# A change to a kernel

A Trainium2 kernel in raw Bass. Each change is traced through the code before it is run; then its result is given, and at the end why.

## The inputs

From the reference program:

~~~python
kernel_name = 'mk_decoder_postln_d4_seqx_r4_945b3a'
~~~

The reference program's inputs, by name, type and shape:

~~~text
x: float32 [16, 128, 256]
ctx_1024: float32 [16, 128, 256]
L0_attn_qkv_w: float32 [256, 768]
L0_attn_qkv_b: float32 [768]
L0_attn_out_w: float32 [256, 256]
L0_attn_out_b: float32 [256]
L0_attn_proj: float32 [16, 16, 64]
L0_xattn_Wq: float32 [256, 256]
L0_xattn_Wk: float32 [256, 256]
L0_xattn_Wv: float32 [256, 256]
L0_ffn_ln1_w: float32 [256]
L0_ffn_ln1_b: float32 [256]
L0_ffn_in_proj_w: float32 [768, 256]
L0_ffn_in_proj_b: float32 [768]
L0_ffn_out_proj_w: float32 [256, 256]
L0_ffn_out_proj_b: float32 [256]
L0_ffn_ln2_w: float32 [256]
L0_ffn_ln2_b: float32 [256]
L0_ffn_router_w: float32 [8, 256]
L0_ffn_w1: float32 [8, 256, 512]
L0_ffn_w2: float32 [8, 512, 256]
L1_attn_norm_w: float32 [256]
L1_attn_Wq: float32 [256, 256]
L1_attn_Wk: float32 [256, 128]
L1_attn_Wv: float32 [256, 128]
L1_attn_Wo: float32 [256, 256]
L1_attn_gate: float32 []
L1_attn_log_temperature: float32 []
L1_xattn_w: float32 [1, 1, 256]
L1_xattn_u: float32 [1, 1, 256]
L1_ffn_wr: float32 [256]
L1_ffn_br: float32 []
L1_ffn_W1: float32 [8, 256, 1024]
L1_ffn_b1: float32 [8, 1024]
L1_ffn_W2: float32 [8, 1024, 256]
L1_ffn_b2: float32 [8, 256]
L2_attn_qkv_w: float32 [256, 768]
L2_attn_c1: float32 []
L2_attn_c2: float32 []
L2_attn_conv1_w: float32 [4, 1, 3]
L2_attn_gn_g: float32 [4]
L2_attn_gn_b: float32 [4]
L2_attn_conv2_w: float32 [1, 4, 3]
L2_attn_conv2_b: float32 [1]
L2_attn_ch_w1: float32 [256, 64]
L2_attn_ch_b1: float32 [64]
L2_attn_ch_w2: float32 [64, 256]
L2_attn_ch_b2: float32 [256]
L2_attn_proj_w: float32 [256, 256]
L2_attn_proj_b: float32 [256]
L2_xattn_Wq: float32 [256, 256]
L2_xattn_bq: float32 [256]
L2_xattn_Wk: float32 [256, 256]
L2_xattn_bk: float32 [256]
L2_xattn_Wv: float32 [256, 256]
L2_xattn_bv: float32 [256]
L2_xattn_Wo: float32 [256, 256]
L2_xattn_bo: float32 [256]
L2_ffn_router_w: float32 [8, 256]
L2_ffn_router_bias: float32 [8]
L2_ffn_sw1: float32 [256, 512]
L2_ffn_sw3: float32 [256, 512]
L2_ffn_sw2: float32 [512, 256]
L2_ffn_ew1: float32 [8, 256, 256]
L2_ffn_ew2: float32 [8, 256, 256]
L3_attn_in_proj_w: float32 [1024, 256]
L3_attn_conv_w: float32 [512, 1, 4]
L3_attn_conv_b: float32 [512]
L3_attn_x_proj_w: float32 [544, 512]
L3_attn_dt_proj_w: float32 [512, 512]
L3_attn_dt_proj_b: float32 [512]
L3_attn_A_log: float32 [512, 16]
L3_attn_D: float32 [512]
L3_attn_out_proj_w: float32 [256, 512]
L3_ffn_k0: bool [512, 1024]
L3_ffn_k1: bool [1024, 1024]
L3_ffn_k2: bool [1024, 256]
L3_ffn_s0: float32 []
L3_ffn_s1: float32 []
L3_ffn_s2: float32 []
~~~

## The kernel

This version passes the check below. Parts that the changes do not touch are left out, as marked.

~~~python
from contextlib import ExitStack
import concourse.bass as bass
from concourse import mybir
F32 = mybir.dt.float32
BF16 = mybir.dt.bfloat16
I32 = mybir.dt.int32
U8 = mybir.dt.uint8
ALU = mybir.AluOpType
ACT = mybir.ActivationFunctionType
AX_X = mybir.AxisListType.X
P = 128
NB = 4
# ... lines 13 to 19 left out
EPS = 1e-5
# ... lines 21 to 23 left out
GROUPS = 4
# ... lines 25 to 31 left out
    def __init__(self, eng, sem):
        self.eng, self.sem, self.n = eng, sem, 0
# ... lines 34 to 41 left out
class Net:
    def __init__(self, nc, cx, params, cols, consts):
        self.nc, self.cx, self.params, self.cols = nc, cx, params, cols
# ... lines 45 to 52 left out
        self.var = sb("ln_var_eps", [P, NB])
        self.rvar = sb("ln_inverse_var", [P, NB])
        self.rstd = sb("ln_rstd", [P, NB])
# ... lines 56 to 65 left out
        self.before = sb("earlier_expert", [P, EXPERTS * EXPERTS])
# ... lines 67 to 71 left out
        self.w_room = [sb(f"weights{i}", [P, n]) for i, n in enumerate(cols["room"])]
# ... lines 73 to 83 left out
    def scratch(self, sub):
        return lambda name, shape, dt=F32: sub.enter_context(
            self.nc.sbuf_tensor(f"{self.stage}{self.group}_{name}", shape, dt))
    def signals(self, n):
        assert n <= 46
        return self.pool[:n]
# ... lines 90 to 94 left out
        room, at = PLACES[sub]
# ... lines 96 to 104 left out
def transposes(pe, net, src, banks, done, src_ready=None, before=0):
# ... lines 106 to 127 left out
    def __init__(self, net, signals, banks=(0, 1)):
        self.net, self.banks = net, banks
        self.var_ready, self.rstd_ready, self.x_ready, self.xT_in_psum = signals
    def run_dve(self, dve, chain, add, g=0):
        net, nc = self.net, self.net.nc
# ... lines 133 to 148 left out
        net, nc = self.net, self.net.nc
# ... lines 150 to 157 left out
        net = self.net
# ... lines 159 to 164 left out
    at = net.table_loads % 8
# ... lines 166 to 172 left out
def inverse_root_dve(net, chain, out, of, room):
    nc = net.nc
    chain(nc.vector.tensor_scalar(out.bitcast(I32), of.bitcast(I32), 1, None, ALU.logical_shift_right))
    chain(nc.vector.tensor_scalar(out.bitcast(I32), out.bitcast(I32), -1.0, FIRST_GUESS, ALU.mult, ALU.add))
    for _ in range(3):
        chain(nc.vector.tensor_tensor(room, out, out, ALU.mult))
        chain(nc.vector.scalar_tensor_tensor(out=room, in0=room, scalar=-0.5, in1=of, op0=ALU.mult, op1=ALU.mult))
        chain(nc.vector.scalar_tensor_tensor(out=out, in0=room, scalar=1.5, in1=out, op0=ALU.add, op1=ALU.mult))
class Norms:
    def __init__(self, net, sb, name, rstd_ready):
        self.net, self.rstd_ready = net, rstd_ready
        self.stats, self.mv = sb(name + "_stats", [P, SEQUENCES, 6]), sb(name + "_mean_var", [P, SEQUENCES, 2])
        self.var, self.rstd, self.room = (sb(name + n, [P, SEQUENCES]) for n in ("_var", "_rstd", "_room"))
    def take(self, chain, n, src):
        chain.step(self.net.nc.vector.bn_stats(self.stats[:, n, :], src))
    def root(self, chain, g):
        nc, of = self.net.nc, slice(NB * g, NB * (g + 1))
# ... lines 190 to 200 left out
class Heads16:
    SIDE = (5, 6, 7)
    STEPS = SEQUENCES + 5
    def __init__(self, net, sub, signals, masked, scale, first, pieces, by_act, steps=STEPS):
        self.STEPS = steps
        self.net, self.masked, self.scale, self.first, self.pieces = net, masked, scale, first, pieces
# ... lines 207 to 230 left out
    def run_pool(self):
        nc, more = self.net.nc, self.values[1]
        nc.gpsimd.memset(more[:, :, :, DH], 1.0).then_inc(self.ones_ready, 1)
        nc.gpsimd.memset(more[:, :, :, DH + 1:SLOT], 0.0).then_inc(self.ones_ready, 1)
# ... lines 235 to 254 left out
        net, done = self.net, 0
# ... lines 256 to 310 left out
    def run_act(self, act, take, rest=None):
# ... lines 312 to 335 left out
    def run_dve(self, dve, chain, take, rest, between=None):
        net, nc = self.net, self.net.nc
# ... lines 338 to 374 left out
    first = [("v", 0, 0), ("v", 0, 1)] if k == 0 else []
# ... lines 376 to 379 left out
FIRST_PIECES = [(kind, 0, m) for kind in "kq" for m in range(4)]
# ... lines 381 to 401 left out
    kind, of = (("x", g - 2), ("c", g - 1), ("y", g - 1), ("", -1))[b]
# ... lines 403 to 407 left out
    def __init__(self, net, sb):
        self.net = net
        self.decay, self.bonus = sb("decay", [P, FT]), sb("bonus", [P, FT])
        self.decays = sb("decays", [P, FT, NB * PAD])
        self.ek, self.ekv = sb("exp_k", [P, NB, PAD]), sb("exp_k_v", [P, NB, PAD])
        self.scans = sb("scans", [P, 4, NB, PAD])
        self.out = sb("quotient", [P, T])
# ... lines 415 to 462 left out
        mult = self.decays[:, n % FT, :]
# ... lines 464 to 473 left out
        nc, f, at = self.net.nc, n % FT, n - self.units[0]
# ... lines 475 to 502 left out
    def __init__(self, net, banks, signals, order, by_act):
        self.net, self.banks, self.by_act = net, banks, by_act
        self.filled, self.taken_act, self.taken_dve = signals
        self.number = {p: n for n, p in enumerate(order)}
        self.act_upto, self.dve_upto = [], []
        for p in order:
            self.act_upto.append((self.act_upto or [0])[-1] + by_act(p))
            self.dve_upto.append((self.dve_upto or [0])[-1] + (not by_act(p)))
# ... lines 511 to 524 left out
def l0_attn(net, prefetch):
# ... lines 526 to 531 left out
    STEPS = 2 * PAIRS + 7
# ... lines 533 to 538 left out
        of = (("x", (k - 8) // 2), ("y", (k - 4) // 2)) if k % 2 == 0 else (("v", k // 2 + 1), ("c", (k - 3) // 2))
# ... lines 540 to 826 left out
                def take(src, kind, g, i):
                    if kind == "k":
                        return nc.scalar.activation(heads.kT[g % 2][:, i, :], src, ACT.Relu,
                                                    bias=w["one_rows"][:, 0:1])
                    return nc.scalar.activation(heads.qT[g % 2][:, i, :], src, ACT.Relu)
# ... lines 832 to 838 left out
                def take(src, kind, g, i):
                    return nc.vector.tensor_scalar(heads.v_heads(g, i),
                                                   src.rearrange("p (b h d) -> p b h d", b=2, h=NH),
                                                   0.0, None, ALU.max)
# ... lines 843 to 884 left out
        first = [("h", 0, 0), ("h", 0, 1)] + FIRST_PIECES + [("h", 1, 0), ("h", 1, 1)]
# ... lines 886 to 892 left out
        before, after = Norms(net, sb, "h", h_root), Norms(net, sb, "x", rstd_ready)
# ... lines 894 to 942 left out
                def take(src, kind, g, i):
                    if kind == "k":
                        return nc.scalar.activation(heads.kT[g % 2][:, i, :], src, ACT.Identity,
                                                    bias=w["bk"][:, i:i + 1])
                    if kind == "q":
                        return nc.scalar.activation(heads.qT[g % 2][:, i, :], src, ACT.Identity,
                                                    bias=w["bq"][:, i:i + 1])
                    if kind == "c":
                        return nc.scalar.copy(cT[:, 0, :], src)
                    ln = "ln1" if kind == "h" else "ln2"
                    return nc.scalar.activation(net.xT_all[:, g, 0, :], src, ACT.Identity,
                                                scale=w[ln + "_w"][:, 0:1], bias=w[ln + "_b"][:, 0:1])
# ... lines 955 to 1094 left out
class Routing:
    def __init__(self, net, sb, name, top_k):
        self.net, self.top_k, self.cols = net, top_k, EXPERT_COLS[name]
        self.tiles = tile_count(top_k)
        wide = [P, SEQUENCES, EXPERTS]
        self.mask = sb("chosen_mask", wide, BF16)
        self.sofar = sb("chosen_so_far", [P, SEQUENCES + 1, EXPERTS], BF16)
        self.rank, self.gates, self.picked = (sb(n, wide) for n in ("slots", "gates", "picked"))
        self.slot = [sb(f"slot{k}", [P, SEQUENCES]) for k in range(top_k)]
        self.slot_no = [sb(f"slot_number{k}", [P, SEQUENCES], I32) for k in range(top_k)]
        self.weight = [sb(f"slot_gate{k}", [P, SEQUENCES]) for k in range(top_k)]
        self.counts, self.need, self.upto, self.part = (sb(n, [P, EXPERTS]) for n in (
            "counts", "tiles_needed", "tiles_up_to", "part"))
        self.whole = sb("whole_tiles", [P, EXPERTS], I32)
        self.past = [sb(f"past{i}", [P, self.tiles, EXPERTS], BF16) for i in range(2)]
        self.expert, self.first, self.row = (sb(n, [P, self.tiles]) for n in ("tile_expert", "tile_first", "tile_row"))
        self.table = sb("tile_table", [P, 2, self.tiles], I32)
        self.scattered = net.scattered
        self.rows_moved = net.rows_moved
        net.rows_moved += top_k
# ... lines 1115 to 1145 left out
        tt = nc.vector.tensor_tensor
# ... lines 1147 to 1160 left out
        tt = nc.vector.tensor_tensor
# ... lines 1162 to 1167 left out
    def table_dve(self, chain):
        net, nc = self.net, self.net.nc
        tt, ts = nc.vector.tensor_tensor, nc.vector.tensor_scalar
# ... lines 1171 to 1192 left out
        net, nc = self.net, self.net.nc
# ... lines 1194 to 1201 left out
class Sparse:
    XT, HIDDEN, OUT = (0, 1), (2, 3, 4, 7), (5, 6)
    def __init__(self, net, sub, name, signals, routing, n_hidden, func, rooms, scale=None, bias=False):
        top_k = routing.top_k
        self.net, self.name, self.top_k, self.n, self.func = net, name, top_k, n_hidden, func
        self.rooms, self.x_rooms, self.scale, self.bias = rooms, min(rooms, 4), scale, bias
        self.tiles = tile_count(top_k)
        (self.xT_in_psum, self.xT_ready, self.hidden_in_psum, self.hidden_ready, self.out_in_psum,
         self.out_ready) = signals[4:10]
        self.stored, self.x_loaded, self.w_loaded = signals[10:12], signals[12:16], signals[16:16 + rooms]
        self.scattered, self.gathered = net.scattered, net.gathered
        self.rows_moved = routing.rows_moved
        self.cols = EXPERT_COLS[name]
        self.slot_no, self.weight, self.table = routing.slot_no, routing.weight, routing.table
        sb = net.scratch(sub)
        self.xt = [sb(f"tile_x{i}", [P, 2, D]) for i in range(self.x_rooms)]
        room = sb("tile_weights", [P, max(rooms * self.cols, top_k * SEQUENCES * D)])
        self.w = [room[:, i * self.cols:(i + 1) * self.cols] for i in range(rooms)]
        self.rows = [tiles(room[:, k * SEQUENCES * D:(k + 1) * SEQUENCES * D], SEQUENCES) for k in range(top_k)]
        self.xT = [sb(f"tile_xT{i}", [P, FT, TILE]) for i in range(2)]
        self.hidden = [sb(f"hidden{i}", [P, n_hidden, TILE]) for i in range(2)]
        self.y = [sb(f"tile_y{i}", [P, 2, D]) for i in range(2)]
# ... lines 1224 to 1228 left out
        at = 2 * self.n * D + m
        return self.w[t % self.rooms][:, at:at + 1]
    def b2(self, t):
        at = 2 * self.n * D + self.n
# ... lines 1233 to 1235 left out
    def run_sp(self, sp, prefetch, at_tile={}):
        net = self.net
# ... lines 1238 to 1245 left out
        def load_w(t):
# ... lines 1247 to 1251 left out
            sp.dma_start(self.w[t % self.rooms],
                         net.params[self.name + "_experts"][:, bass.ds(at, self.cols)]).then_inc(
# ... lines 1254 to 1256 left out
        sp.wait_ge(self.scattered, 16 * SEQUENCES * (self.rows_moved + self.top_k))
# ... lines 1258 to 1272 left out
            engine.wait_ge(self.stored[i], 16 * ((self.tiles + 1 - i) // 2))
# ... lines 1274 to 1279 stand in the diff
                    self.rows[k][:, b, :], None, net.slots_dram,
                    bass.IndirectOffsetOnAxis(ap=self.slot_no[k][:, b:b + 1], axis=0)).then_inc(
                        self.gathered[b // NB], 16)
    def run_pe(self, pe):
        net, units = self.net, self.n // 2
        per_xT = 1 if self.scale is None else 2
# ... lines 1286 to 1324 left out
        net, units = self.net, self.n // 2
# ... lines 1326 to 1339 left out
    def run_dve(self, dve):
        net, nc = self.net, self.net.nc
# ... lines 1342 to 1354 left out
        for t in range(self.tiles):
# ... lines 1356 to 1365 left out
                ins = nc.vector.tensor_copy(self.y[t % 2][:], bank)
# ... lines 1367 to 1373 stand in the diff
                return nc.vector.tensor_tensor(net.r[:, b, :], base[:, n, :], self.rows[0][:, n, :], ALU.add)
            chain(nc.vector.scalar_tensor_tensor(
                out=net.r[:, b, :], in0=self.rows[0][:, n, :], scalar=self.weight[0][:, n:n + 1],
                in1=base[:, n, :], op0=ALU.mult, op1=ALU.add))
            return nc.vector.scalar_tensor_tensor(
                out=net.r[:, b, :], in0=self.rows[1][:, n, :], scalar=self.weight[1][:, n:n + 1],
# ... lines 1380 to 1398 stand in the diff
        take(out)
PLACES_IN_BLOCK = P // SEQUENCES
class Homes:
    def __init__(self, net):
        self.net = net
        room = net.ctx_room[1][:].rearrange("p b d -> p (b d)")
        self.slot_no = [room[:, k * SEQUENCES:(k + 1) * SEQUENCES].bitcast(I32) for k in range(2)]
        self.weight = [room[:, k * SEQUENCES:(k + 1) * SEQUENCES] for k in range(2, 4)]
        at = 4 * SEQUENCES
        self.pick_seq = room[:, at:at + SEQUENCES]
        self.keep_place = room[:, at + SEQUENCES:at + SEQUENCES + PLACES_IN_BLOCK]
        self.spread = [room[:, P * (k + 1):P * (k + 2)] for k in range(4)]
        self.numbers = room[:, 5 * P:5 * P + 2 * SEQUENCES]
# ... lines 1412 to 1435 left out
def l0_ffn_experts(net, prefetch):
    nc = net.nc
    w = net.weights("l0_ffn_experts")
    with ExitStack() as sub:
        dve_steps, spread_ready, brought = net.signals(40)[37:]
        experts = Sparse(net, sub, "l0_ffn_experts", net.signals(25), net.routing, 4, ACT.Gelu, rooms=4,
                         scale=(w["ln2_w"], w["ln2_b"]))
        homes, route = Homes(net), net.routing
# ... lines 1444 to 1447 left out
        with nc.Block() as block:
# ... lines 1449 to 1462 left out
            def _(dve):
                chain = Chain(dve, dve_steps)
                homes.spread_dve(chain, [a[:] for a in route.slot + route.weight], spread_ready)
                homes.take_dve(dve, chain, BROUGHT, brought)
                nc.vector.engine_nop().then_inc(dve_steps, 1)
                experts.run_dve(dve)
    net.homes = homes
# ... lines 1470 to 1477 stand in the diff
        self.stats = sb("turn_stats", [P, rounds, 4 * NB, 6])
        self.mv = sb("turn_mean_var", [P, rounds, 4 * NB, 2])
# ... lines 1480 to 1490 stand in the diff
    def roots(self, chain, i):
# ... lines 1492 to 1513 stand in the diff
    def scale(self, i, kind, b):
        return self.rstd[:, self.ORDER.index(i), kind.start + b:kind.start + b + 1]
    def bias(self, i, kind, b):
        return self.shift[:, self.ORDER.index(i), kind.start + b:kind.start + b + 1]
def l1_attn(net, prefetch):
# ... lines 1519 to 1521 left out
    with ExitStack() as sub:
# ... lines 1523 to 1525 left out
        length, inverse, room = (sb(n, [P, NB, 6]) for n in ("square_sum", "inverse_length", "root_room"))
# ... lines 1527 to 1536 left out
        (hT_in_psum, hT_ready, qkv_in_psum, squares_ready, reduced, v_ready, ones_ready, unit_ready, unitT_in_psum,
         unitT_ready, scores_ready, max_ready, neg_ready, negT_in_psum, negT_ready, shifted_ready, exp_ready,
         sums_ready, context_ready, cT_in_psum, cT_ready, y_ready, r_ready, rstd_ready, x1_ready, gate_ready,
         wkv_in_psum, gated, added, x2_ready, temp_ready, dve_steps, *wkv_loaded) = net.signals(36)
# ... lines 1541 to 1547 stand in the diff
        route.begin(route_signals)
        keys, octave, fl, above = (sb(n, [P, SEQUENCES]) for n in ("keys", "octave", "floor", "above"))
        whole = sb("whole", [P, SEQUENCES], I32)
        ROUNDS, COUNT = (slice(0, 4), slice(4, 8), slice(8, 16)), 7
        turns = Turns(net, sb, rstd_ready)
# ... lines 1553 to 1555 left out
        def x_of(g):
            return net.x_all[:, NB * g:NB * (g + 1), :]
        with nc.Block() as block:
# ... lines 1559 to 1567 left out
            def _(pe):
                pe.wait_ge(net.ready["l1_attn"], 16)
                def turn_x(g):
                    pe.wait_ge(arrived, NB * (g + 1))
                    if g == 1:
                        pe.wait_ge(v_ready, NB)
# ... lines 1574 to 1598 left out
                def four(u, lhs_tile, rhs_tile, mask, done, shift):
# ... lines 1600 to 1610 left out
                    for a in range(4):
                        b, i = 2 * u + a // 2, a % 2
                        for j in range(2):
                            rows = slice(HD * j, HD * (j + 1))
# ... lines 1615 to 1633 left out
                def sums(g):
# ... lines 1635 to 1637 left out
                    pe.wait_ge(v_ready, NB * following)
# ... lines 1639 to 1697 left out
            def _(act):
                def take_x(g):
                    for f in range(FT):
                        act.wait_ge(hT_in_psum, 2 * g + f + 1)
# ... lines 1702 to 1720 stand in the diff
                        nc.scalar.copy(qkT[:, k, :], net.banks[UNIT_T[k]][:]).then_inc(unitT_ready, 1)
                def exponential(g):
                    if g:
                        act.wait_ge(sums_ready, NB * g)
                    for u in range(2):
                        for j in range(2):
                            act.wait_ge(shifted_ready, 4 * g + 2 * u + j + 1)
                            nc.scalar.activation(
                                probs[:, j, 2 * u:2 * u + 2, :, :].rearrange("p b i q -> p (b i q)"),
                                net.banks[SCORES[u][j]][:], ACT.Exp, scale=temp[:, 0:1]).then_inc(exp_ready, 1)
                def take_context(g):
                    if g:
                        act.wait_ge(y_ready, NB * g)
                    for f in range(FT):
                        act.wait_ge(cT_in_psum, 2 * g + f + 1)
                        nc.scalar.activation(contextT[:, f, :], net.banks[CT[f]][:], ACT.Copy,
                                             scale=w["gate"][:, 0:1]).then_inc(cT_ready, 1)
                def normalise(g, i, kind, done):
                    turns.wait(act, i)
                    for b in range(NB):
                        nc.scalar.activation(x_of(g)[:, b, :], x_of(g)[:, b, :], ACT.Identity,
                                             scale=turns.scale(i, kind, b),
                                             bias=turns.bias(i, kind, b)).then_inc(done, 1)
                def sigmoid(g):
# ... lines 1745 to 1747 left out
                    nc.scalar.activation(gate[:], x_of(g), ACT.Sigmoid).then_inc(gate_ready, 1)
                def arrive(g):
                    normalise(g, turns.round_of_new(g), turns.NEW, arrived)
                act.wait_ge(net.ready["l1_attn"], 16)
# ... lines 1752 to 1761 stand in the diff
                        take_x(g + 1)
                        take_qkv(g + 1)
                    exponential(g)
                    if g:
                        normalise(g - 1, g, turns.LN1, x1_ready)
                    if g + 1 < GROUPS:
                        take_unit(g + 1)
                    take_context(g)
                    if g:
# ... lines 1771 to 1778 stand in the diff
                normalise(GROUPS - 1, GROUPS + 1, turns.LN2, x2_ready)
            @block.vector
            def _(dve):
                chain = Chain(dve, dve_steps)
                tt, ts, stt = nc.vector.tensor_tensor, nc.vector.tensor_scalar, nc.vector.scalar_tensor_tensor
                def arrive(g):
                    dve.wait_ge(net.x_back[1][g], 16)
                    for b in range(NB):
# ... lines 1787 to 1796 stand in the diff
                        nc.vector.reduce_sum(length[:, b, :], squares[:, b, :, :], AX_X).then_inc(reduced, 1)
                    dve.wait_ge(reduced, NB * (g + 1))
# ... lines 1799 to 1805 stand in the diff
                    for b in range(NB):
                        dve.wait_ge(v_ready, NB * g + b + 1)
# ... lines 1808 to 1810 left out
                def maxima(g):
# ... lines 1812 to 1821 left out
                    ts(mx[:], mx[:], -1.0, None, ALU.mult).then_inc(neg_ready, 1)
# ... lines 1823 to 1843 left out
                def second(g):
# ... lines 1845 to 1851 left out
                    tt(x_of(g), x_of(g), gate[:], ALU.add).then_inc(added, 1)
# ... lines 1853 to 1859 left out
                def choose(i):
# ... lines 1861 to 1868 left out
                    chain(ts(down, down, float(ROWS), None, ALU.mult))
# ... lines 1870 to 1876 left out
                    route.slots_dve(chain, ROUNDS[i])
# ... lines 1878 to 1891 stand in the diff
                        second(g - 2)
                    if g:
                        residual(g - 1)
# ... lines 1895 to 1904 stand in the diff
                        keys_of(0)
# ... lines 1906 to 1910 left out
                turns.roots(chain, GROUPS)
# ... lines 1912 to 1914 left out
                turns.roots(chain, GROUPS + 1)
# ... lines 1916 to 1921 left out
            @block.gpsimd
# ... lines 1923 to 1929 stand in the diff
    net.end_sublayer()
# ... lines 1931 to 1965 left out
def l2_attn(net, prefetch):
# ... lines 1967 to 1971 left out
    with ExitStack() as sub:
# ... lines 1973 to 1978 left out
        rows_in = sb("rows", [CT_, P + 2])
# ... lines 1980 to 1986 left out
        mean = sb("feature_sums", [P, FT, NB])
# ... lines 1988 to 1998 left out
        with nc.Block() as block:
# ... lines 2000 to 2062 left out
            def _(dve):
                chain = Chain(dve, dve_steps)
                tt, ts, stt = nc.vector.tensor_tensor, nc.vector.tensor_scalar, nc.vector.scalar_tensor_tensor
# ... lines 2066 to 2155 left out
def l2_xattn(net, prefetch):
# ... lines 2157 to 2159 left out
    with ExitStack() as sub:
# ... lines 2161 to 2168 left out
        with nc.Block() as block:
# ... lines 2170 to 2204 left out
                def take(src, kind, g, i):
                    if kind == "k":
                        return nc.scalar.activation(heads.kT[g % 2][:, i, :], src, ACT.Identity,
                                                    bias=w["bk"][:, i:i + 1])
                    if kind == "q":
                        return nc.scalar.activation(heads.qT[g % 2][:, i, :], src, ACT.Identity,
                                                    bias=w["bq"][:, i:i + 1])
                    return nc.scalar.copy(cT[:, 0, :] if kind == "c" else net.xT_all[:, g, 0, :], src)
                heads.run_act(act, take)
            @block.vector
            def _(dve):
                chain = Chain(dve, dve_steps)
                dve.wait_ge(net.ready["l2_xattn"], 16)
                def take(src, kind, g, i):
                    if kind == "v":
                        bias = w["bv"].rearrange("p (h d) -> p h d", h=NH).unsqueeze(1)
                        return nc.vector.tensor_tensor(heads.v_heads(g, i),
                                                       src.rearrange("p (b h d) -> p b h d", b=2, h=NH),
                                                       bias.broadcast_to([P, 2, NH, DH]), ALU.add)
                    if kind == "y":
                        dve.wait_ge(xb_ready, g + 1)
                        x = x_all[:, NB * g + 2 * i:NB * g + 2 * i + 2, :]
                        return nc.vector.tensor_tensor(x, x, src.rearrange("p (b d) -> p b d", b=2), ALU.add)
                    return nc.vector.tensor_copy(cT[:, 1, :] if kind == "c" else net.xT_all[:, g, 1, :], src)
# ... lines 2229 to 2251 left out
def kept_for_arrival(net):
    room = net.ctx_room[0][:].rearrange("p b d -> p (b d)")
    at = [room[:, k * SEQUENCES:(k + 1) * SEQUENCES] for k in range(4)]
    return [a.bitcast(I32) for a in at[0:2]], at[2:4]
def l2_ffn(net, prefetch):
# ... lines 2257 to 2259 left out
    with ExitStack() as sub:
# ... lines 2261 to 2268 left out
        gates, every = route.gates, slice(0, SEQUENCES)
# ... lines 2270 to 2279 left out
        with nc.Block() as block:
# ... lines 2281 to 2336 left out
            def _(dve):
                chain = Chain(dve, dve_steps)
                tt, ts = nc.vector.tensor_tensor, nc.vector.tensor_scalar
# ... lines 2340 to 2392 left out
DI, STATES, TAPS = 512, 16, 4
# ... lines 2394 to 2413 left out
class StepWeights:
    BANKS = (2, 3, 4, 7)
    def __init__(self, net, signals):
        self.net, (self.in_psum, self.steps) = net, signals
        room, at = PLACES["l3_attn"]
        w = {}
        for name, n in net.cols["l3_attn"]:
            w[name] = net.w_room[room][:, at:at + n]
            at += n
        self.rank, self.dt = tiles(w["w_rank"], DT_), tiles(w["w_dt"], DT_)
        self.taps = w["w_dt"].rearrange("p (m n) -> p m n", m=DT_ * TAPS)
        self.conv_w = w["conv_w"]
# ... lines 2426 to 2432 left out
    def run_act(self, act):
        net = self.net
# ... lines 2435 to 2437 left out
        for k in range(DT_ * TAPS):
            net.nc.scalar.activation(self.taps[:, k, :], net.ident[:], ACT.Copy,
                                     scale=self.conv_w[:, k:k + 1]).then_inc(self.steps, 1)
        act.wait_ge(self.steps, DT_ + DT_ * TAPS)
def l3_attn(net, prefetch):
# ... lines 2443 to 2448 left out
    with ExitStack() as sub:
# ... lines 2450 to 2473 left out
        arrived = net.signals(39)[38]
        weights_of_step = StepWeights(net, net.signals(41)[39:])
        base = tiles(net.xT_all[:].rearrange("p g f t -> p (g f t)"), SEQUENCES)
        def rows_of(k, n):
# ... lines 2478 to 2484 stand in the diff
            return ap.rearrange("p (b t) -> p b t", b=NB)
        def x_of(g):
            return net.x_all[:, g * NB:(g + 1) * NB, :]
        def gate_by_z(engine, wait, g, m):
            wait(z_ready, g + 1)
            wait(y_taken, DT_ * (g + 1))
            engine.tensor_tensor(u[g % 3][:, m, :], u[g % 3][:, m, :], zs[:, m, :], ALU.mult).then_inc(yz_ready, 1)
        def normalise(engine, wait, g, b):
            wait(rstd_ready, g + 1)
            engine.tensor_scalar(x_of(g)[:, b, :], net.r[:, b, :], net.mv[:, b, 0:1], net.rstd[:, b:b + 1],
# ... lines 2495 to 2497 left out
        with nc.Block() as block:
# ... lines 2499 to 2613 left out
            def _(act):
# ... lines 2615 to 2678 left out
                def decay(n):
                    g, half_, s = n // UNITS, n % UNITS // STATES, n % STATES
                    for j in range(2):
# ... lines 2682 to 2685 left out
                        nc.scalar.activation(by_seq(net.banks[DECAY[j]][:])[:, :, 1:],
                                             by_seq(dt[:, m, :])[:, :, 1:], ACT.Exp,
                                             scale=a[:, m * STATES + s:m * STATES + s + 1]).then_inc(decay_ready, 1)
# ... lines 2689 to 2763 left out
            def _(dve):
                chain = Chain(dve, dve_steps)
                tt, ts, stt = nc.vector.tensor_tensor, nc.vector.tensor_scalar, nc.vector.scalar_tensor_tensor
# ... lines 2767 to 2772 left out
                def statistics(g):
# ... lines 2774 to 2778 left out
                    nc.vector.reciprocal(net.rvar[:], net.var[:]).then_inc(var_ready, 1)
# ... lines 2780 to 2797 left out
                def arrive(g):
                    for b in range(NB):
                        n = NB * g + b
                        arrival.sum_dve(dve, chain, net.r[:, b, :], base[:, n, :], n, lambda r: chain.step(
                            nc.vector.bn_stats(net.stats[:, b, :], r)))
                    chain.settle()
                    aggregate_dve(net, chain)
                    inverse_root_dve(net, chain, net.rstd[:], net.var[:], net.rvar[:])
                    for b in range(NB):
                        ts(x_of(g)[:, b, :], net.r[:, b, :], net.mv[:, b, 0:1], net.rstd[:, b:b + 1], ALU.subtract,
                           ALU.mult).then_inc(arrived, 1)
# ... lines 2809 to 2812 left out
                for g in range(GROUPS):
                    arrive(g)
                    dve.wait_ge(arrived, NB * (g + 1))
# ... lines 2816 to 2831 left out
            def _(pool):
# ... lines 2833 to 2858 left out
                def residual(g, i):
# ... lines 2860 to 2866 stand in the diff
                    lost_part(0, m)
# ... lines 2868 to 2902 left out
            def _(sp):
                sp.wait_ge(arrived, SEQUENCES)
# ... lines 2905 to 2918 left out
def l3_xattn(net, prefetch):
    nc = net.nc
    net.stage = "l3_xattn"
    with ExitStack() as sub:
# ... lines 2923 to 2925 left out
        with nc.Block() as block:
# ... lines 2927 to 2942 left out
            def _(act):
                for b in range(NB):
                    act.wait_ge(kv_in_psum, b + 1)
                    nc.scalar.activation(kv[:, b, :, :].rearrange("p f d -> p (f d)"), net.banks[2 + b][:],
                                         ACT.Copy, scale=1.0 / P).then_inc(kv_ready, 1)
# ... lines 2948 to 2958 left out
class Parts:
    def __init__(self, room):
        self.high, self.middle, self.low = room
        self.each = room
def l3_ffn(net, prefetch):
    nc = net.nc
    w = net.weights("l3_ffn")
    with ExitStack() as sub:
        sb = net.scratch(sub)
        scale = sb("scales", [P, 2])
        room = sb("sign_weights", [P, 12288], BF16)
# ... lines 2970 to 2990 left out
        with nc.Block() as block:
# ... lines 2992 to 2998 left out
            def _(pe):
# ... lines 3000 to 3002 left out
                def first(g):
# ... lines 3004 to 3050 left out
            def _(act):
# ... lines 3052 to 3059 left out
                for n in range(LAST):
# ... lines 3061 to 3069 left out
                    nc.scalar.activation(full[n % 3][:], bank(m)[:], ACT.Relu,
                                         scale=scale[:, n // 8 % 2:n // 8 % 2 + 1]).then_inc(full_ready, 1)
# ... lines 3072 to 3076 left out
            def _(dve):
# ... lines 3078 to 3114 left out
                nc.vector.tensor_scalar(scale[:, 1:2], w["s1"], 2.0, None, ALU.mult).then_inc(scale_ready, 1)
# ... lines 3116 to 3163 left out
def decoder(nc, x, ctx, out, params, cols, consts):
    with ExitStack() as cx:
        net = Net(nc, cx, params, cols, consts)
        io_done = cx.enter_context(nc.semaphore("io_done"))
        constants_ready = cx.enter_context(nc.semaphore("constants_ready"))
        zeros_ready = cx.enter_context(nc.semaphore("zeros_ready"))
        ctxT_in_psum = cx.enter_context(nc.semaphore("ctxT_in_psum"))
        taken_act = cx.enter_context(nc.semaphore("turned_taken_by_act"))
        taken_dve = cx.enter_context(nc.semaphore("turned_taken_by_dve"))
        xT_in_psum = cx.enter_context(nc.semaphore("xT_in_psum"))
        net.ready = {s: cx.enter_context(nc.semaphore(f"{s}_weights_ready")) for s in SUBLAYERS}
        net.ctx_ready = [cx.enter_context(nc.semaphore(f"ctx{i}_ready")) for i in range(2)]
# ... lines 3176 to 3181 stand in the diff
        net.x_back = [[cx.enter_context(nc.semaphore(f"x_back{i}_group{g}")) for g in range(GROUPS)]
                      for i in range(2)]
        out_stored = cx.enter_context(nc.semaphore("out_stored"))
        between = [nc.dram_tensor(f"stream{i}", x.shape, F32).ap() for i in range(2)]
        net.wkv = nc.dram_tensor("context_quotients", [GROUPS, P, FT * T], F32).ap()
        net.c_rows = nc.dram_tensor("state_outputs", [GROUPS, STATES, T], F32).ap()
        net.slots_dram = nc.dram_tensor("expert_slots", [EXPERTS * ROWS + SPARE_ROWS, D], F32).ap()
# ... lines 3189 to 3220 left out
        net.zero_slots = zero_slots
        net.store_group, net.store_across, net.store_out = store_group, store_across, store_out
        net.load_groups = load_groups
# ... lines 3224 to 3308 left out
        def routing(scope, name, top_k):
            net.routing = Routing(net, lambda n, shape, dt=F32: scope.enter_context(
                nc.sbuf_tensor(f"{name}_route_{n}", shape, dt)), name, top_k)
        with ExitStack() as early:
            room = lambda name, shape, dt=F32: early.enter_context(nc.sbuf_tensor(name, shape, dt))
# ... lines 3314 to 3335 left out
def rows(a):
# ... lines 3337 to 3355 left out
        at = (h % 8) * DH
# ... lines 3357 to 3438 left out
        return nc.dram_tensor(name, a.shape, mybir.dt.from_np(a.dtype), kind="ExternalInput").ap()
# ... lines 3440 to 3456 left out
        "before": np.tile(np.tril(np.ones((EXPERTS, EXPERTS), np.float32), -1).reshape(1, -1), (P, 1)),
# ... lines 3458 to 3467 left out
~~~

## The check

Each version is built for the chip and then run in the instruction-level simulator with its race detector on. The run must end, and the outputs must be finite and agree with the reference within bounds. A version can fail by a data race, a semaphore race, a deadlock, NaN or inf, wrong values, a read of memory that it has not written, or a refusal by the build. The simulator fills memory that was never written with NaN and refuses most reads of bytes that still belong to an earlier tile. The race detector takes semaphore waits and drains, with what follows from them, as order. Queue order serves between TensorE's matmuls and transposes, except in the row-tile case below; on another engine it does not order a compute instruction's write after an earlier compute instruction's read, whatever the distance. It also counts as data races, when nothing orders them, two engines on one PSUM bank and 32-partition quadrant, reads included; two matmuls from different row tiles of one tiling mode into one bank and quadrant; and two Pool instructions in which different Q7 cores both read or both write the same 16 partitions, the cores being counted from each operand's start partition. A wait on an engine's compute instruction covers its earlier compute instructions. Most reads of SBUF or PSUM bytes last written under another tensor's name are refused, padding included.

## Change 1, to the kernel above

~~~diff
--- before.py
+++ after.py
@@ -1274,6 +1274,7 @@
     def run_pool(self, pool):
         net, nc = self.net, self.net.nc
         self.wait_stored(pool)
+        net.rows_landed = [n + 16 * NB * self.top_k for n in net.rows_landed]
         for b in range(SEQUENCES):
             for k in range(self.top_k):
                 nc.gpsimd.indirect_dma_start(
@@ -1367,7 +1368,7 @@
             ins.then_inc(self.out_ready, 1)
     def add(self, dve, chain, g, base):
         net, nc = self.net, self.net.nc
-        dve.wait_ge(self.gathered[g], 16 * NB * (self.rows_moved + self.top_k))
+        dve.wait_ge(self.gathered[g], net.rows_landed[g] + 16 * NB * self.top_k)
         def of(b):
             n = g * NB + b
             if self.top_k == 1:
@@ -1380,19 +1381,29 @@
                 in1=net.r[:, b, :], op0=ALU.mult, op1=ALU.add)
         return of
 class Arrival:
-    def __init__(self, net, slot_no, weight, moved, rows):
-        self.net, self.slot_no, self.weight, self.moved, self.rows = net, slot_no, weight, moved, rows
-    def run_pool(self):
+    def __init__(self, net, slot_no, weight, rows):
+        self.net, self.slot_no, self.weight, self.rows = net, slot_no, weight, rows
+        net.first_landed += 16 * len(slot_no)
+        self.first_landed = net.first_landed
+        for g in range(1, GROUPS):
+            net.rows_landed[g] += 16 * NB * len(slot_no)
+        self.landed = list(net.rows_landed)
+    def run_pool(self, hold):
         net, nc = self.net, self.net.nc
         for n in range(SEQUENCES):
+            if n % NB == 0:
+                hold(n // NB)
             for k, slot_no in enumerate(self.slot_no):
                 nc.gpsimd.indirect_dma_start(
                     self.rows(k, n), None, net.slots_dram,
-                    bass.IndirectOffsetOnAxis(ap=slot_no[:, n:n + 1], axis=0)).then_inc(net.gathered[n // NB], 16)
+                    bass.IndirectOffsetOnAxis(ap=slot_no[:, n:n + 1], axis=0)).then_inc(
+                        net.gathered[n // NB] if n >= NB else net.first_rows[n], 16)
     def sum_dve(self, dve, chain, out, base, n, take):
         stt = self.net.nc.vector.scalar_tensor_tensor
-        if n % NB == 0:
-            dve.wait_ge(self.net.gathered[n // NB], 16 * NB * (self.moved + len(self.slot_no)))
+        if n < NB:
+            dve.wait_ge(self.net.first_rows[n], self.first_landed)
+        elif n % NB == 0:
+            dve.wait_ge(self.net.gathered[n // NB], self.landed[n // NB])
         for k, weight in enumerate(self.weight):
             chain(stt(out=out, in0=self.rows(k, n), scalar=weight[:, n:n + 1], in1=out if k else base, op0=ALU.mult,
                       op1=ALU.add))
@@ -1470,8 +1481,9 @@
     net.end_sublayer()
 Q_HEADS, KV_HEADS, HD = 4, 2, 64
 class Turns:
-    LN2, LN1, RMS, NEW = slice(0, 4), slice(4, 8), slice(8, 12), slice(12, 16)
-    ORDER = [-4, -2, -3, -1] + list(range(GROUPS + 2))
+    LN2, LN1, NEW, RMS = slice(0, 4), slice(4, 8), slice(8, 12), slice(12, 16)
+    ORDER = [-4, -3] + list(range(GROUPS + 2))
+    EPS_RMS = 1e-6
     def __init__(self, net, sb, rstd_ready):
         self.net, self.rstd_ready = net, rstd_ready
         rounds = len(self.ORDER)
@@ -1480,11 +1492,11 @@
         self.var, self.rstd, self.room, self.shift = (sb("turn_" + n, [P, rounds, 4 * NB])
                                                       for n in ("var", "rstd", "room", "shift"))
     def round_of_new(self, g):
-        return (-4, -3)[g] if g < 2 else g - 3
+        return (-4, -3)[g] if g < 2 else g - 2
     def members(self, i):
-        if i < -2:
-            return [self.NEW]
-        of = ((self.LN2, i - 2), (self.LN1, i - 1), (self.RMS, i + 2), (self.NEW, i + 3 if i >= -1 else -1))
+        if i < 0:
+            return [self.NEW, self.RMS]
+        of = ((self.LN2, i - 2), (self.LN1, i - 1), (self.NEW, i + 2), (self.RMS, i + 2))
         return [kind for kind, g in of if 0 <= g < GROUPS]
     def take(self, chain, i, kind, b, src):
         chain.step(self.net.nc.vector.bn_stats(self.stats[:, self.ORDER.index(i), kind.start + b, :], src))
@@ -1492,22 +1504,23 @@
         nc, r, members = self.net.nc, self.ORDER.index(i), self.members(i)
         tt, ts = nc.vector.tensor_tensor, nc.vector.tensor_scalar
         mean, var = self.mv[:, r, :, 0], self.mv[:, r, :, 1]
+        measured = [kind for kind in members if kind is not self.RMS]
         chain.settle()
-        for kind in members:
+        for kind in measured:
             for n in range(kind.start, kind.stop):
                 chain.step(nc.vector.bn_aggr(self.mv[:, r, n, :], self.stats[:, r, n, :]))
         chain.settle()
-        for kind in members:
-            if kind is self.RMS:
-                chain(tt(self.var[:, r, kind], mean[:, kind], mean[:, kind], ALU.mult))
-                chain(nc.vector.scalar_tensor_tensor(out=self.var[:, r, kind], in0=self.var[:, r, kind], scalar=1e-6,
-                                                     in1=var[:, kind], op0=ALU.add, op1=ALU.add))
-            else:
-                chain(ts(self.var[:, r, kind], var[:, kind], EPS, None, ALU.add))
-        of = slice(members[0].start, members[-1].stop)
-        inverse_root_dve(self.net, chain, self.rstd[:, r, of], self.var[:, r, of], self.room[:, r, of])
+        of = slice(measured[0].start, measured[-1].stop)
+        chain(ts(self.var[:, r, of], var[:, of], EPS, None, ALU.add))
+        new, rms, every = self.NEW, self.RMS, slice(members[0].start, members[-1].stop)
+        if rms in members:
+            chain(ts(self.var[:, r, rms], var[:, new], 1.0 + self.EPS_RMS, self.EPS_RMS * EPS, ALU.mult, ALU.add))
+        inverse_root_dve(self.net, chain, self.rstd[:, r, every], self.var[:, r, every], self.room[:, r, every])
         chain(nc.vector.scalar_tensor_tensor(out=self.shift[:, r, of], in0=mean[:, of], scalar=-1.0,
                                              in1=self.rstd[:, r, of], op0=ALU.mult, op1=ALU.mult))
+        if rms in members:
+            chain(tt(self.room[:, r, new], self.var[:, r, new], self.rstd[:, r, new], ALU.mult))
+            chain(tt(self.rstd[:, r, rms], self.rstd[:, r, rms], self.room[:, r, new], ALU.mult))
         nc.vector.engine_nop().then_inc(self.rstd_ready, 1)
     def wait(self, engine, i):
         engine.wait_ge(self.rstd_ready, self.ORDER.index(i) + 1)
@@ -1541,7 +1554,7 @@
         counted, counts_taken, *route_signals = net.signals(40)[36:]
         arrived = net.signals(41)[40]
         rows = [sb(f"rows{k}", [P, SEQUENCES, D]) for k in range(2)]
-        arrival = Arrival(net, net.homes.slot_no, net.homes.weight, 0, lambda k, n: rows[k][:, n, :])
+        arrival = Arrival(net, net.homes.slot_no, net.homes.weight, lambda k, n: rows[k][:, n, :])
         choice = net.weights("l1_ffn")
         net.weights("l1_attn")
         route = net.routing
@@ -1702,19 +1715,20 @@
                         nc.scalar.activation(net.xT_all[:, g, f, :], net.banks[HT[f]][:], ACT.Copy,
                                              scale=w["norm_w"][:, f:f + 1]).then_inc(hT_ready, 1)
                 def take_qkv(g):
-                    turns.wait(act, g - 2)
+                    of = turns.round_of_new(g)
+                    turns.wait(act, of)
                     for b in range(NB):
                         act.wait_ge(qkv_in_psum, NB * g + b + 1)
                         if g:
                             act.wait_ge(reduced, NB * (g - 1) + b + 1)
                         nc.scalar.activation(squares[:, b, :, :].rearrange("p h d -> p (h d)"),
                                              net.banks[QKV[b]][:, 0:6 * HD], ACT.Square,
-                                             scale=turns.scale(g - 2, turns.RMS, b)).then_inc(squares_ready, 1)
+                                             scale=turns.scale(of, turns.RMS, b)).then_inc(squares_ready, 1)
                         if g >= 2 and b == 0:
                             act.wait_ge(sums_ready, NB * (g - 1))
                         nc.scalar.activation(v[g % 2][:, b, :, 0:HD],
                                              net.banks[QKV[b]][:, 6 * HD:].rearrange("p (h d) -> p h d", h=2),
-                                             ACT.Copy, scale=turns.scale(g - 2, turns.RMS, b)).then_inc(v_ready, 1)
+                                             ACT.Copy, scale=turns.scale(of, turns.RMS, b)).then_inc(v_ready, 1)
                 def take_unit(g):
                     for k in range(3):
                         act.wait_ge(unitT_in_psum, 3 * g + k + 1)
@@ -1752,10 +1766,9 @@
                 nc.scalar.activation(temp[:], w["log_temperature"], ACT.Exp).then_inc(temp_ready, 1)
                 arrive(0)
                 take_x(0)
+                take_qkv(0)
                 arrive(1)
-                take_qkv(0)
                 take_unit(0)
-                arrive(2)
                 act.wait_ge(temp_ready, 1)
                 for g in range(GROUPS):
                     if g + 1 < GROUPS:
@@ -1771,8 +1784,8 @@
                         sigmoid(g - 1)
                     if g >= 2:
                         normalise(g - 2, g, turns.LN2, x2_ready)
-                    if g == 0:
-                        arrive(3)
+                    if g + 2 < GROUPS:
+                        arrive(g + 2)
                 normalise(GROUPS - 1, GROUPS, turns.LN1, x1_ready)
                 sigmoid(GROUPS - 1)
                 normalise(GROUPS - 2, GROUPS, turns.LN2, x2_ready)
@@ -1787,10 +1800,6 @@
                         x = x_of(g)[:, b, :]
                         arrival.sum_dve(dve, chain, x, x, NB * g + b, lambda x: turns.take(
                             chain, turns.round_of_new(g), turns.NEW, b, x))
-                def mean_squares(g):
-                    dve.wait_ge(arrived, NB * (g + 1))
-                    for b in range(NB):
-                        turns.take(chain, g - 2, turns.RMS, b, x_of(g)[:, b, :])
                 def unit_length(g):
                     for b in range(NB):
                         dve.wait_ge(squares_ready, NB * g + b + 1)
@@ -1799,7 +1808,7 @@
                     flat = lambda ap: ap[:].rearrange("p b h -> p (b h)")
                     chain(ts(flat(length), flat(length), 1e-24, None, ALU.max))
                     inverse_root_dve(net, chain, flat(inverse), flat(length), flat(room))
-                    rms = turns.rstd[:, turns.ORDER.index(g - 2), turns.RMS]
+                    rms = turns.rstd[:, turns.ORDER.index(turns.round_of_new(g)), turns.RMS]
                     chain(tt(inverse[:], inverse[:], rms.unsqueeze(2).broadcast_to([P, NB, 6]), ALU.mult))
                     if g:
                         dve.wait_ge(unitT_in_psum, 3 * g)
@@ -1878,14 +1887,9 @@
                 route.clear_dve(chain)
                 arrive(0)
                 turns.roots(chain, -4)
-                mean_squares(0)
-                turns.roots(chain, -2)
                 arrive(1)
                 turns.roots(chain, -3)
                 unit_length(0)
-                arrive(2)
-                mean_squares(1)
-                turns.roots(chain, -1)
                 for g in range(GROUPS):
                     maxima(g)
                     if g >= 2:
@@ -1895,10 +1899,8 @@
                     take_max(g)
                     if g + 1 < GROUPS:
                         unit_length(g + 1)
-                    if g + 3 < GROUPS:
-                        arrive(g + 3)
                     if g + 2 < GROUPS:
-                        mean_squares(g + 2)
+                        arrive(g + 2)
                     turns.roots(chain, g)
                     if g == GROUPS - 1:
                         dve.wait_ge(net.ready["l1_ffn"], 16)
@@ -1923,7 +1925,10 @@
             def _(pool):
                 for values in v:
                     nc.gpsimd.memset(values[:, :, :, HD], 1.0).then_inc(ones_ready, 1)
-                arrival.run_pool()
+                def hold(g):
+                    if g >= 2:
+                        pool.wait_ge(arrived, NB * g)
+                arrival.run_pool(hold)
                 for of in ROUNDS:
                     pool.wait_ge(x2_ready, of.stop)
                     route.scatter_pool(pool, net.x_all, of)
@@ -2478,7 +2483,7 @@
             g, b = divmod(n, NB)
             room = ring[g][:] if k else (zs, u[2])[g // 2][:, 2 * (g % 2):2 * (g % 2) + 2, :]
             return room.rearrange("p m t -> p (m t)")[:, b * D:(b + 1) * D]
-        arrival = Arrival(net, *kept_for_arrival(net), net.rows_moved - 2, rows_of)
+        arrival = Arrival(net, *kept_for_arrival(net), rows_of)
         number = {}
         rows_ = 2 * STATES
         def by_seq(ap):
@@ -2860,7 +2865,10 @@
                     pool.wait_ge(taken, number["y", g, i] + 1)
                     tt(net.r[:, 2 * i:2 * i + 2, :], net.r[:, 2 * i:2 * i + 2, :],
                        x_of(g)[:, 2 * i:2 * i + 2, :], ALU.add).then_inc(r_ready, 1)
-                arrival.run_pool()
+                def hold(g):
+                    if g >= 2:
+                        pool.wait_ge(arrived, NB * (g - 1))
+                arrival.run_pool(hold)
                 for m in range(DT_):
                     if m < 2:
                         rest(0, m)
@@ -3176,6 +3184,9 @@
         net.scattered = cx.enter_context(nc.semaphore("rows_scattered"))
         net.gathered = [cx.enter_context(nc.semaphore(f"rows_gathered{g}")) for g in range(GROUPS)]
         net.rows_moved = 0
+        net.rows_landed = [0] * GROUPS
+        net.first_rows = [cx.enter_context(nc.semaphore(f"first_rows{b}")) for b in range(NB)]
+        net.first_landed = 0
         net.slots_zeroed = cx.enter_context(nc.semaphore("slots_zeroed"))
         x_stored = [cx.enter_context(nc.semaphore(f"x_stored{i}")) for i in range(2)]
         net.wkv_stored = cx.enter_context(nc.semaphore("wkv_stored"))
~~~

### Trace

1. The diff, hunk by hunk.
 - `Sparse.run_pool` adds 16*NB*top_k to every entry of `net.rows_landed` at trace time.
 - `Sparse.add` waits `gathered[g]` for `rows_landed[g]` plus its own rows.
 - `Arrival` loses `moved`, counts in its constructor, sends rows 0..3 to `first_rows[n]`, and gets a `hold` hook.
 - `Turns`: NEW becomes 8:12 and RMS 12:16, ORDER has 8 rounds, and `members` and `roots` are rewritten.
 - l1_attn Act: `take_qkv` uses `round_of_new(g)`, and `arrive` calls move.
 - l1_attn DVE: `mean_squares` goes, `arrive` and `roots` move, and `unit_length` reads another round.
 - l1_attn and l3_attn Pool: `hold` waits on `arrived`.
 - `decoder`: `rows_landed`, four semaphores `first_rows`, and `first_landed`.

2. Do the counts of the first arrival agree? `len(slot_no)` is 2. `first_landed` is 32, and each `first_rows[n]` gets two gathers of 16, so 32. For g=1..3, `rows_landed` is 128 and `gathered[g]` gets 4*2*16 = 128. Entry 0 stays 0, and `gathered[0]` is not touched. All waits ask for the full total of gathers outstanding on their semaphore, so the partial-completion hazard the Trainium skill describes for DMAs sharing one semaphore (the page "DMA: Bandwidth & Descriptors") does not arise.

3. Later users: the old l3 wait was 16*4*(rows_moved-2+2). With moves of 2, 1 and 2 that is 320. New: 128, plus 64 from a one-row `run_pool`, plus 128, which is 320 for groups 1..3. `first_rows` asks for 64 and gets 32+32. These agree if top_k is 1 in l1_ffn, which the old `top_k == 1` branch suggests.

4. Does `add` see the base before `run_pool` raises it? If the Vector function is traced first, group 0 waits 0+64 and group 1 waits 128+64, which are met exactly. If Pool were traced first, group 0 would wait 128 against 64 and hang. The block that calls both is left out. The printed l1_attn and l3_attn blocks define Vector before Pool; that does not settle this block, so it remains a risk.

5. The rounds. `round_of_new` gives -4, -3, 0, 1 for g=0..3. ORDER indices are 0, 1, 2, 3. DVE calls `roots` in the order -4, -3, 0, 1, 2, 3, 4, 5, and each adds one to `rstd_ready`, so `index + 1` is the right level for every round.

6. Members. i=-4 and -3: NEW, RMS. i=0: NEW(2), RMS(2). i=1: LN1(0), NEW(3), RMS(3). i=2: LN2(0), LN1(1). i=3: LN2(1), LN1(2). i=4: LN2(2), LN1(3). i=5: LN2(3). With the new slice order, `measured` is contiguous in each, for instance 4:12 for i=1, and `every` is 4:16. No never-written column is read: `mv` is written for `measured`, `self.var[rms]` by the `ts` line, and `room` in `every` by the inverse root.

7. Is the RMS algebra right? The arrived row is (x-mean)/sqrt(v+EPS), so its mean square is v/(v+EPS). The wanted factor is 1/sqrt(v/(v+EPS)+1e-6), equal to sqrt(v+EPS)/sqrt(v(1+1e-6)+1e-6*EPS). The `ts` reads `var[:, new]`, the local view of `mv`, hence v without EPS, and forms exactly the second radicand. `room[new]` is (v+EPS)*rstd = sqrt(v+EPS), and the last `tt` multiplies. The value matches up to rounding.

8. Same-engine hazards in `roots`: the skill's VectorE page says DRAIN does not make a read-after-write safe. Each added `tt` and `ts` is inside `chain(...)`, the form that every dependent pair of `inverse_root_dve` already relies on, and the `engine_nop` follows the last one. The operands are fp32 SBUF slices, legal for VectorE.

9. The removed `mean_squares` carried `dve.wait_ge(arrived, NB*(g+1))`. What did it cover? DVE later touches `x_of(g)` in `residual(g)`, after Act's in-place write in `arrive(g)`. PE's `turn_x(g)` waits `arrived` at NB*(g+1), and the projection that the residual adds comes after it on PE. The residual must wait for that projection, so the order would follow through PE; the body of `residual` is left out. `unit_length(g)` does not read x.

10. Act's read of the RMS factors: `take_qkv(0)` waits level 1, `take_qkv(1)` level 2, `take_qkv(2)` level 3, `take_qkv(3)` level 4. DVE's `unit_length(2)` runs in trip 1, after `roots(0)` in trip 0. `unit_length(3)` runs in trip 2, after `roots(1)`. Both are ordered.

11. The prelude. Act: `arrive(0)`, `take_x(0)`, `take_qkv(0)`, `arrive(1)`, `take_unit(0)`. DVE: roots(-4), `arrive(1)`, roots(-3), `unit_length(0)`. Pool issues groups 0 and 1 unheld, so `gathered[1]` reaches 128. `take_qkv(0)` needs only group 0. `turn_x(1)` waits v_ready 4 and arrived 8; both come before `take_unit(0)` on Act, so neither position of it before the unit transposes locks.

12. Trip 0. Pool at `hold(2)` needs arrived 8, given by Act's `arrive(1)`. DVE's `unit_length(1)` needs squares and v of group 1, which Act issues before `exponential(0)`. DVE then reaches `arrive(2)` and `roots(0)`. Act's `arrive(2)` comes after `take_context(0)` and gives arrived 12, which lets `hold(3)` pass. Trip 1: DVE `arrive(3)`, `roots(1)`; Act's `normalise(0, 1, LN1)` waits level 4 after `take_qkv(2)`, so `unit_length(2)` is not starved. Act's `arrive(3)` gives 16 before trip 2. In trip 3 nothing more arrives.

13. Can PE ask for arrived 12 too early? Act now gives it only after `take_context(0)`. If PE placed `turn_x(2)` before the context transposes of trip 0, a cycle would close. Act's order takes `take_x(g+1)` at the head of trip g, which suits `turn_x(2)` in trip 1. The PE loop is left out, so this stays a second risk.

14. Does a scatter overwrite `slots_dram` before late gathers read it? The first needs x2_ready 4, from `normalise(0, 2, LN2)`, which waits round 2. DVE reached `roots(2)` after `arrive(3)` in trip 1, having waited `gathered[3]`, and groups 0..2 before it. That closes it through DVE's waits.

15. l3: `hold(2)` needs arrived 4 and `hold(3)` needs 8, both incremented by DVE's `arrive(0)` and `arrive(1)`. A cycle would need DVE to wait, before or between those two, on Pool work issued after the holds. The lines before and after the printed loop of `arrive(g)` are left out. The `k=0` rows of group 1 lie in `zs`, which `gate_by_z` needs for z, so full group work between arrivals is unlikely.

16. Weighing: the printed lines show no fault. The riskiest new access is the DVE residual on `x_of(g)` without its own `arrived` wait, closed by `turn_x`'s `pe.wait_ge(arrived, NB * (g + 1))`. The remaining danger is a deadlock from hidden trace order or PE order. The forecast is a pass, with deadlock as the alternative.

Verdict before the run: it passes the check (chance of passing: 73 in 100).

### Result

The version passed the check. It also gave the right result on a Trainium2 chip.

## Why change 1 passed

A near version failed with a semaphore race:

~~~text
SemaphoreRace: Pool (I-22171) drains, which waits for semaphore $141 signal41 to reach 64, the software DGE's count for the DMAs it queued on it, but the semaphore is at 32 after being decremented or cleared without a dma_reset: on hardware Pool is still waiting (dma_reset the semaphore before clearing it).
~~~

From that version to this one:

~~~diff
--- before.py
+++ after.py
@@ -1382,6 +1382,8 @@
         return of
 class Arrival:
-    def __init__(self, net, slot_no, weight, rows, first):
-        self.net, self.slot_no, self.weight, self.rows, self.first = net, slot_no, weight, rows, first
+    def __init__(self, net, slot_no, weight, rows):
+        self.net, self.slot_no, self.weight, self.rows = net, slot_no, weight, rows
+        net.first_landed += 16 * len(slot_no)
+        self.first_landed = net.first_landed
         for g in range(1, GROUPS):
             net.rows_landed[g] += 16 * NB * len(slot_no)
@@ -1396,9 +1398,9 @@
                     self.rows(k, n), None, net.slots_dram,
                     bass.IndirectOffsetOnAxis(ap=slot_no[:, n:n + 1], axis=0)).then_inc(
-                        net.gathered[n // NB] if n >= NB else self.first[n], 16)
+                        net.gathered[n // NB] if n >= NB else net.first_rows[n], 16)
     def sum_dve(self, dve, chain, out, base, n, take):
         stt = self.net.nc.vector.scalar_tensor_tensor
         if n < NB:
-            dve.wait_ge(self.first[n], 16 * len(self.slot_no))
+            dve.wait_ge(self.net.first_rows[n], self.first_landed)
         elif n % NB == 0:
             dve.wait_ge(self.net.gathered[n // NB], self.landed[n // NB])
@@ -1553,6 +1555,5 @@
         arrived = net.signals(41)[40]
         rows = [sb(f"rows{k}", [P, SEQUENCES, D]) for k in range(2)]
-        arrival = Arrival(net, net.homes.slot_no, net.homes.weight, lambda k, n: rows[k][:, n, :],
-                          net.signals(45)[41:])
+        arrival = Arrival(net, net.homes.slot_no, net.homes.weight, lambda k, n: rows[k][:, n, :])
         choice = net.weights("l1_ffn")
         net.weights("l1_attn")
@@ -2483,5 +2484,5 @@
             room = ring[g][:] if k else (zs, u[2])[g // 2][:, 2 * (g % 2):2 * (g % 2) + 2, :]
             return room.rearrange("p m t -> p (m t)")[:, b * D:(b + 1) * D]
-        arrival = Arrival(net, *kept_for_arrival(net), rows_of, net.signals(45)[41:])
+        arrival = Arrival(net, *kept_for_arrival(net), rows_of)
         number = {}
         rows_ = 2 * STATES
@@ -3185,4 +3186,6 @@
         net.rows_moved = 0
         net.rows_landed = [0] * GROUPS
+        net.first_rows = [cx.enter_context(nc.semaphore(f"first_rows{b}")) for b in range(NB)]
+        net.first_landed = 0
         net.slots_zeroed = cx.enter_context(nc.semaphore("slots_zeroed"))
         x_stored = [cx.enter_context(nc.semaphore(f"x_stored{i}")) for i in range(2)]
~~~

The easiest break was the choice of semaphore for the first four rows. A gather goes through Pool's software DGE, whose count for a semaphore keeps growing. The near version used `net.signals(45)[41:]` in both arrivals and waited for `16 * len(self.slot_no)`, which is 32 each time. The message says Pool's drain waits for `signal41` to reach 64, the DGE's count, while the semaphore stands at 32 after being decremented or cleared without a `dma_reset`. Two arrivals of 32 make 64. The clear between them is likely sublayer cleanup; its lines are left out.

This version creates `first_rows{b}` in `decoder`, outside the signal pool, and prints no clear of it. With no clear between the arrivals, semaphore and DGE count agree, and `net.first_landed += 16 * len(slot_no)` makes the waits 32, then 64. The rule comes from the message; the DMA page asks for a dedicated semaphore that is 0 at first DMA use. Groups 1 to 3 stay cumulative as well: 128, then 192 after `l1_ffn`, then 320.

The new RMS factor also holds: `1.0 + self.EPS_RMS` and `self.EPS_RMS * EPS` give the mean square of a normalised row plus 1e-6, times v+EPS.

The trace in hindsight. Steps 2 and 3 decided the counts: 32 and 64 for the first rows, 128 and 320 for the later groups. They checked totals, yet never asked whether `first_rows` could be cleared between arrivals or why it is not in the signal pool, which is the risk the near version exposes. Steps 4, 9, 13 and 15 rested on left-out lines: the trace order around `Sparse.add`, the body of `residual`, the PE loop, and the lines around l3's arrival loop; step 3 took `top_k` of 1 from a branch. The pass settles the hang doubts of steps 4, 13 and 15 and the race doubt of step 9 for the simulator; the run on the chip gave the right result.

To carry over. When a change moves Pool-issued DMAs onto another semaphore, check that nothing clears or decrements it between uses without a `dma_reset`, and, where it is not cleared, that each later wait also counts the increments of the earlier uses.
